# A change to a kernel

A Trainium2 kernel in Tile. Each change is traced through the code before it is run; then its result is given, and at the end why.

## The inputs

The reference program's inputs, by name, type and shape:

~~~text
L0_attn_hidden_states: float32 [16, 256, 128]
L0_attn_Wq: float32 [128, 128]
L0_attn_bq: float32 [128]
L0_attn_Wk: float32 [128, 128]
L0_attn_bk: float32 [128]
L0_attn_Wv: float32 [128, 128]
L0_attn_bv: float32 [128]
L0_attn_Wfq: float32 [128, 128]
L0_attn_bfq: float32 [128]
L0_attn_Wfk: float32 [128, 128]
L0_attn_bfk: float32 [128]
L0_ffn_norm_scale: float32 [128]
L0_ffn_gate_w: float32 [32, 128]
L0_ffn_gate_b: float32 [32]
L0_ffn_w1: float32 [32, 256, 128]
L0_ffn_b1: float32 [32, 256]
L0_ffn_w2: float32 [32, 128, 128]
L0_ffn_b2: float32 [32, 128]
~~~

## The kernel

This version passes the check below.

~~~python
import math
from collections import deque
from contextlib import ExitStack
import concourse.bass as bass
import concourse.tile as tile
from concourse import mybir
from concourse.masks import make_identity
from concourse._compat import with_exitstack
F32 = mybir.dt.float32
BF16 = mybir.dt.bfloat16
U32 = mybir.dt.uint32
I32 = mybir.dt.int32
AF = mybir.ActivationFunctionType
ALU = mybir.AluOpType
AX = mybir.AxisListType
PE = mybir.EngineType.PE
POOL = mybir.EngineType.Pool
PSUM = bass.MemoryType.PSUM
DRAM = bass.MemoryType.DRAM
P = 128
NJ = 4
TB = NJ * P
SEQ = 2
GB = 4
GJ = GB * NJ
NE = 32
TOPK = 4
NH = 16
HD = 8
KVW = P + NH
EW = 3 * P
RB = 5
assert P * TOPK + NE * (RB - 1) == P * RB
BW = RB * P
BT = 25
RT = BT * RB
NT = (GJ * P + NE * (BT - 1)) // BT
NT = -(-NT // NJ) * NJ
NQ = NT // NJ
NB = NT * BT
LIMIT = 7.0
ALPHA = 1.702
EPS = 1e-5
SILU_LIMIT = ALPHA * LIMIT / (1.0 + math.exp(-ALPHA * LIMIT))
NONE = -1.0e38
ROUND = 8388608.0
@with_exitstack
def kernel_body(
    ctx: ExitStack,
    tc: tile.TileContext,
    x: bass.AP,
    wq: bass.AP,
    wk: bass.AP,
    wv: bass.AP,
    wfq: bass.AP,
    wfk: bass.AP,
    bq: bass.AP,
    bk: bass.AP,
    bv: bass.AP,
    bfq: bass.AP,
    bfk: bass.AP,
    norm_scale: bass.AP,
    gate_w: bass.AP,
    gate_b: bass.AP,
    w1: bass.AP,
    b1: bass.AP,
    w2: bass.AP,
    b2: bass.AP,
    out: bass.AP,
):
    nc = tc.nc
    n_tok = x.shape[0]
    n_blk = n_tok // TB
    n_grp = n_blk // GB
    x_blk = x.rearrange("(b i p s) h -> b p i (s h)", i=SEQ, p=P, s=2)
    out_blk = out.rearrange("(b i p s) h -> b p i (s h)", i=SEQ, p=P, s=2)
    const = ctx.enter_context(tc.tile_pool(name="const", bufs=1))
    wpool = ctx.enter_context(tc.tile_pool(name="weights", bufs=1))
    grp = ctx.enter_context(tc.tile_pool(name="grp", bufs=2))
    tmp = ctx.enter_context(tc.tile_pool(name="tmp", bufs=2))
    small = ctx.enter_context(tc.tile_pool(name="small", bufs=2))
    ep = ctx.enter_context(tc.tile_pool(name="ep", bufs=2))
    dram = ctx.enter_context(tc.tile_pool(name="dram", bufs=1, space=DRAM))
    ps_h = ctx.enter_context(tc.tile_pool(name="ps_h", bufs=2, space=PSUM))
    ps_t = ctx.enter_context(tc.tile_pool(name="ps_t", bufs=2, space=PSUM))
    ps_o = ctx.enter_context(tc.tile_pool(name="ps_o", bufs=1, space=PSUM))
    ps_bg = ctx.enter_context(tc.tile_pool(name="ps_bg", bufs=3, space=PSUM))
    x_tiles = {}
    def load_x(b):
        xt = tmp.tile([P, NJ, P], F32, tag="rows", name=f"x_{b}", bufs=8)
        nc.sync.dma_start(xt.rearrange("p (i s) h -> p i (s h)", i=SEQ), x_blk[b])
        x_tiles[b] = xt
    for b in range(GB):
        load_x(b)
    def column(ap, name):
        t = const.tile([P, 1], F32, tag=name, name=name)
        nc.sync.dma_start(t, ap.rearrange("(p o) -> p o", o=1))
        return t
    def spread(ap, name, place=None):
        t = place
        if t is None:
            t = const.tile([P, ap.shape[0]], F32, tag=name, name=name)
        nc.sync.dma_start(t, ap.partition_broadcast(P))
        return t
    def square(ap, name, place=None):
        t = place
        if t is None:
            t = wpool.tile([P, P], F32, tag=name, name=name)
        nc.sync.dma_start(t, ap)
        return t
    ns_c = column(norm_scale, "ns_c")
    gate_sb = wpool.tile([P, NE], F32, tag="gate_sb", name="gate_sb")
    nc.sync.dma_start(gate_sb, gate_w)
    gb_s = spread(gate_b, "gb_s")
    b1_sb = tmp.tile([P, NE, 2], F32, tag="b1_sb", name="b1_sb", bufs=1)
    nc.sync.dma_start(b1_sb, b1)
    ident = const.tile([P, P], F32, tag="ident", name="ident")
    make_identity(nc, ident)
    def select(t, pattern, base, step):
        nc.gpsimd.affine_select(
            out=t, in_=t, compare_op=ALU.is_ge, fill=0.0,
            base=base, pattern=pattern, channel_multiplier=step,
        )
    upto_self = const.tile([P, 2, P], BF16, tag="upto_self", name="upto_self")
    nc.gpsimd.memset(upto_self, 1.0)
    select(upto_self[:, 0, :], [[1, P]], 0, -1)
    nc.vector.tensor_copy(upto_self[:, 1, :], ident)
    zero = tmp.tile([P, NJ * P], F32, tag="x1", name="zero", bufs=3)
    nc.gpsimd.memset(zero, 0.0)
    xs = [dram.tile([NB + GJ * P, BW], F32, tag=f"xs_{g}", name=f"xs_{g}") for g in range(n_grp)]
    ys = [dram.tile([NB, BW], F32, tag=f"ys_{g}", name=f"ys_{g}") for g in range(n_grp)]
    FILLS = NT // NJ // 2
    def cleared(g, pieces):
        part = NB * BW // P // (NT // NJ)
        rows = xs[g][0:NB, :].rearrange("n w -> (n w)").rearrange(
            "(p i c w) -> p i c w", p=P, i=FILLS, w=part
        )
        for i in pieces:
            nc.sync.dma_start(
                rows[:, i], zero[:, 0:part].unsqueeze(1).to_broadcast([P, 2, part])
            )
    w_sb = wpool.tile([P, NE, EW], F32, tag="w_sb", name="w_sb")
    for c in range(NE // 8):
        s = slice(c * 8, (c + 1) * 8)
        nc.sync.dma_start(w_sb[:, s, 0 : 2 * P], w1[:, s].rearrange("h e t f -> h e (t f)"))
    cleared(0, range(FILLS))
    for c in range(NE // 8):
        s = slice(c * 8, (c + 1) * 8)
        nc.sync.dma_start(w_sb[:, s, 2 * P : EW], w2[:, s])
    w_flat = w_sb.rearrange("p e c -> p (e c)")
    b2_sb = wpool.tile([P, P], F32, tag="b2_sb", name="b2_sb")
    for t in range(NJ):
        nc.sync.dma_start(b2_sb[t * NE : (t + 1) * NE, :], b2)
    banks = deque([(ps_bg, "bg")])
    def bank(name):
        pool, tag = banks[0]
        banks.rotate(-1)
        return pool.tile([P, TB], F32, tag=tag, name=name)
    wq_sb, wk_sb, wv_sb = square(wq, "wq_sb"), square(wk, "wk_sb"), square(wv, "wv_sb")
    fold_a, fold_b = (
        tmp.tile([P, RB, P], F32, tag="gt", name=f"fold_{i}", bufs=4) for i in range(2)
    )
    wfq_sb = square(wfq, "wfq_sb", fold_a[:, 0, :])
    wfk_sb = square(wfk, "wfk_sb", fold_a[:, 1, :])
    bq_c, bk_c = column(bq, "bq_c"), column(bk, "bk_c")
    bv_s = spread(bv, "bv_s", fold_a[:, 2, :])
    bfq_s = spread(bfq, "bfq_s", fold_a[:, 3, :])
    bfk_s = spread(bfk, "bfk_s", fold_a[:, 4, :])
    def transposed(src, name, pool=None, tag="bg"):
        width = src.shape[2]
        pt = (pool or ps_bg).tile([P, TB], F32, tag=tag, name=name)
        for j in range(NJ):
            nc.tensor.transpose(pt[:width, j * P : (j + 1) * P], src[:, j, :], ident)
        return pt
    less = fold_b[:, 0, :]
    nc.vector.tensor_scalar(less, ident, -1.0 / P, ns_c, ALU.add, ALU.mult)
    even = fold_b[:, 1, :]
    nc.gpsimd.memset(even, -1.0 / P)
    def folded(w, bias, chosen, name):
        width = bias.shape[1]
        pw = ps_h.tile([P, TB], F32, tag="ph", name=f"pw_{name}")[:, 0:width]
        nc.tensor.matmul(pw, less, w, start=True, stop=False)
        nc.tensor.matmul(pw, chosen, bias, start=False, stop=True)
        if len(w.shape) > 2:
            pw = pw.rearrange("p (e c) -> p e c", e=w.shape[1])
        nc.scalar.copy(w, pw)
    nc.vector.tensor_scalar(gb_s, gb_s, 1.0 / P, None, ALU.mult)
    folded(gate_sb, gb_s, ident, "gate")
    def fold_experts():
        for c in range(NE // 2):
            folded(
                w_sb[:, 2 * c : 2 * c + 2, 0 : 2 * P], b1_w.rearrange("p r f -> p (r f)"),
                pairs[c // (NE // 4)][:, c % (NE // 4), :], f"w{c}",
            )
        nc.vector.tensor_scalar(b2_sb, b2_sb, ALPHA, None, ALU.mult)
    def fold_attention():
        for w_a, b_a, w_b, b_b, name in (
            (wk_sb, bk_c, wfk_sb, bfk_s, "k"), (wq_sb, bq_c, wfq_sb, bfq_s, "q"),
        ):
            pw = ps_h.tile([P, TB], F32, tag="ph", name=f"pwa_{name}")
            nc.tensor.transpose(pw[:, 0:P], w_a, ident)
            c = small.tile([P, 1], F32, tag="wc", name=f"wc_{name}")
            nc.vector.tensor_reduce(c, pw[:, 0:P], AX.X, ALU.add)
            nc.vector.tensor_scalar(c, c, b_a, 1.0 / P, ALU.subtract, ALU.mult)
            wT = tmp.tile([P, P], F32, tag="wb", name=f"wT_{name}", bufs=1)
            nc.vector.tensor_scalar(wT, pw[:, 0:P], c, None, ALU.subtract)
            nc.tensor.matmul(pw[:, P : 2 * P], wT, w_b, start=True, stop=True)
            nc.vector.scalar_tensor_tensor(
                w_a, b_b, 1.0 / P, pw[:, P : 2 * P], ALU.mult, ALU.add
            )
        pw = ps_h.tile([P, TB], F32, tag="ph", name="pwa_v")
        nc.tensor.matmul(
            pw[:, 0:P], even, wv_sb, start=True, stop=True
        )
        wv_b = tmp.tile([P, P], F32, tag="wb", name="wv_b", bufs=1)
        nc.vector.scalar_tensor_tensor(wv_b, bv_s, 1.0 / P, pw[:, 0:P], ALU.mult, ALU.add)
        nc.vector.tensor_tensor(wv_sb, wv_sb, wv_b, ALU.add)
    def moments(srcs, name):
        n = len(srcs) * NJ
        bufs = 2 if len(srcs) == 1 else 1
        stats = small.tile(
            [P, n, nc.vector.BN_STATS_DIM], F32, tag=f"stats{n}", name=f"st_{name}", bufs=bufs
        )
        mv = small.tile(
            [P, n, nc.vector.BN_AGGR_DIM], F32, tag=f"mv{n}", name=f"mv_{name}", bufs=bufs
        )
        for j in range(n):
            nc.vector.bn_stats(stats[:, j, :], srcs[j // NJ][:, j % NJ, :])
            nc.vector.bn_aggr(mv[:, j, :], stats[:, j, :])
        return mv
    def coefficients(srcs, name):
        mv = moments(srcs, name)
        mean, var = mv[:, :, 0], mv[:, :, 1]
        n = len(srcs) * NJ
        bufs = 2 if len(srcs) == 1 else 1
        def new(tag, k):
            return small.tile([P, k, n], F32, tag=f"{tag}{n}", name=f"{tag}_{name}", bufs=bufs)
        rr, sq, ra, co = new("rr", 2), new("sq", 2), new("ra", 1)[:, 0, :], new("co", 4)
        nc.vector.tensor_scalar(rr[:, 0, :], var, EPS, None, ALU.add)
        nc.vector.reciprocal(ra, rr[:, 0, :])
        nc.vector.tensor_tensor(ra, ra, var, ALU.mult)
        nc.vector.tensor_scalar(rr[:, 1, :], ra, EPS, None, ALU.add)
        nc.scalar.activation(sq, rr, AF.Sqrt)
        nc.vector.reciprocal(rr, sq)
        nc.vector.tensor_tensor(co[:, 0, :], rr[:, 0, :], rr[:, 1, :], ALU.mult)
        nc.vector.tensor_tensor(co[:, 1, :], co[:, 0, :], mean, ALU.mult)
        nc.vector.tensor_scalar(co[:, 1, :], co[:, 1, :], -1.0, 1.0, ALU.mult, ALU.add)
        nc.vector.tensor_scalar(co[:, 2, :], rr[:, 0, :], 0.5, 1.0, ALU.mult, ALU.add)
        nc.vector.scalar_tensor_tensor(
            co[:, 3, :], rr[:, 0, :], -0.5, mean, ALU.mult, ALU.mult
        )
        return co
    class Block:
        pass
    class Group:
        def __init__(self, g, name):
            self.g, self.name = g, name
            self.blocks = []
            self.n = grp.tile([P, GB], BF16, tag="n", name=f"n_{name}", bufs=3)
            self.row = grp.tile([P, 2, GJ], U32, tag="row", name=f"row_{name}", bufs=3)
        def held(self, b, tag, shape, dtype, bufs):
            t = grp.tile(shape, dtype, tag=tag, name=f"{tag}_{self.name}{b}", bufs=bufs)
            setattr(self.blocks[b], tag, t)
        def enter(self, b):
            self.blocks.append(Block())
            self.held(b, "tn", [P, NJ, P], F32, GB + 1)
            self.blocks[b].xr = dram.tile(
                [P, NJ * P], F32, tag=f"xr_{self.name}{b}", name=f"xr_{self.name}{b}"
            )
            self.held(b, "rank", [P, P], BF16, 2 * GB + 2)
            self.held(b, "combT", [P, P], F32, 2 * GB + 2)
            return self.blocks[b]
        def sort(self, b):
            self.held(b, "seg", [P, P], F32, 2 * GB + 2)
            self.held(b, "seg_b", [P, P], BF16, 2 * GB + 2)
            self.held(b, "off", [P, P], BF16, 2 * GB + 2)
            return self.blocks[b]
    def split(src, dtype, engine, tag, name, bufs=1):
        dst = tmp.tile([P, NJ, P], dtype, tag=tag, name=f"{tag}_{name}", bufs=bufs)
        if engine is nc.scalar:
            for t in range(NJ):
                engine.mul(dst[:, t, :], src, own[:, t : t + 1])
        else:
            engine.tensor_tensor(
                dst, src.unsqueeze(1).to_broadcast([P, NJ, P]),
                own.unsqueeze(2).to_broadcast([P, NJ, P]), ALU.mult,
            )
        return dst
    def route(st, src, b, co):
        name = f"{st.name}{b}"
        k = st.enter(b)
        tn = k.tn
        for j in range(NJ):
            nc.vector.tensor_scalar(
                tn[:, j, :], src[:, j, :], co[:, 0, j : j + 1], co[:, 1, j : j + 1],
                ALU.mult, ALU.add,
            )
        yield
        pt = transposed(tn, f"pt_{name}")
        tT = tmp.tile([P, TB], F32, tag="cols", name=f"tT_{name}", bufs=6)
        nc.scalar.copy(tT, pt)
        xr = tmp.tile([P, NJ, P], F32, tag="xr", name=f"xr_{name}", bufs=3)
        for j in range(NJ):
            nc.scalar.activation(
                xr[:, j, :], src[:, j, :], AF.Identity, scale=co[:, 2, j : j + 1],
                bias=co[:, 3, j : j + 1],
            )
        nc.scalar.dma_start(k.xr, xr.rearrange("p j h -> p (j h)"))
        yield
        pgate = bank(f"pgate_{name}").rearrange("p (j e) -> p j e", j=NJ)
        for j in range(NJ):
            nc.tensor.matmul(
                pgate[:, j, 0:NE], tT[:, j * P : (j + 1) * P], gate_sb, start=True, stop=True
            )
        g = small.tile([P, NJ, NE + TOPK], F32, tag="gates", name=f"gates_{name}")
        nc.gpsimd.memset(g[:, :, NE:], NONE)
        nc.scalar.copy(g[:, :, 0:NE], pgate[:, :, 0:NE])
        yield
        v8 = small.tile([P, NJ, 8], F32, tag="v8", name=f"v8_{name}")
        left = small.tile([P, NJ, NE + TOPK], F32, tag="left", name=f"left_{name}")
        for j in range(NJ):
            nc.vector.max(v8[:, j, :], g[:, j, 0:NE])
        nc.vector.memset(v8[:, :, TOPK:], NONE)
        for j in range(NJ):
            nc.vector.match_replace(left[:, j, :], v8[:, j, :], g[:, j, :], 2.0 * NONE)
        m = small.tile([P, NJ, NE], BF16, tag="m", name=f"m_{name}")
        nc.vector.tensor_tensor(m, left[:, :, 0:NE], g[:, :, 0:NE], ALU.not_equal)
        comb = small.tile([P, NJ, NE], F32, tag="comb", name=f"comb_{name}")
        nc.vector.tensor_tensor(
            comb, g[:, :, 0:NE], v8[:, :, 0:1].to_broadcast([P, NJ, NE]), ALU.subtract
        )
        nc.scalar.activation(comb, comb, AF.Exp)
        yield
        prank = bank(f"prank_{name}")
        nc.tensor.matmul(
            prank[:, 0 : 2 * P], m.rearrange("p j e -> p (j e)"),
            upto_self.rearrange("p c t -> p (c t)"), start=True, stop=True,
        )
        n = small.tile([P, 1], F32, tag="n32", name=f"n32_{name}")
        nc.vector.tensor_scalar(
            n, prank[:, P - 1 : P], 1.0 / RB, (RB - 1) / (2.0 * RB), ALU.mult, ALU.add
        )
        nc.vector.tensor_scalar(st.n[:, b : b + 1], n, ROUND, ROUND, ALU.add, ALU.subtract)
        mT = small.tile([P, P], BF16, tag="mT", name=f"mT_{name}")
        nc.scalar.copy(mT, prank[:, P : 2 * P])
        nc.vector.tensor_tensor(k.rank, prank[:, 0:P], mT, ALU.mult)
        nc.vector.tensor_tensor(comb, comb, m, ALU.mult)
        ws = small.tile([P, NJ], F32, tag="ws", name=f"ws_{name}")
        nc.vector.tensor_reduce(ws, comb, AX.X, ALU.add)
        nc.vector.reciprocal(ws, ws)
        nc.vector.tensor_scalar(ws, ws, 0.5 / ALPHA, None, ALU.mult)
        nc.vector.tensor_tensor(
            comb, comb, ws.unsqueeze(2).to_broadcast([P, NJ, NE]), ALU.mult
        )
        yield
        pc = bank(f"pc_{name}")
        nc.tensor.transpose(pc[:, 0:P], comb.rearrange("p j e -> p (j e)"), ident)
        nc.scalar.copy(k.combT, pc[:, 0:P])
        yield
    scattered = {}
    def dispatch(st):
        name, n = st.name, st.n
        nx = small.tile([P, GB + 1], BF16, tag="nx", name=f"nx_{name}")
        nc.vector.memset(nx[:, 0:1], 0.0)
        with nc.allow_low_precision("whole numbers up to 128"):
            for b in range(GB):
                nc.vector.tensor_tensor(
                    nx[:, b + 1 : b + 2], nx[:, b : b + 1], n[:, b : b + 1], ALU.add
                )
        pq = bank(f"pq_{name}")
        nc.tensor.matmul(pq[:, 0:GB], tri, n, start=True, stop=True)
        nc.tensor.matmul(pq[:, 8 : 8 + GB], same, nx[:, 0:GB], start=True, stop=False)
        nc.tensor.matmul(pq[:, 8 : 8 + GB], late, n, start=False, stop=True)
        nc.tensor.matmul(pq[:, 16:18], same, nx[:, GB - 1 : GB + 1], start=True, stop=True)
        lo = small.tile([P, GB], F32, tag="lo", name=f"lo_{name}")
        hi = small.tile([P, GB], F32, tag="hi", name=f"hi_{name}")
        at = small.tile([P, GB], F32, tag="at", name=f"at_{name}")
        nc.vector.tensor_copy(lo, pq[:, 0:GB])
        nc.vector.tensor_tensor(hi, lo, n, ALU.add)
        nc.vector.tensor_tensor(at, pq[:, 8 : 8 + GB], lo, ALU.subtract)
        nt = small.tile([P, 2], F32, tag="nt", name=f"nt_{name}")
        nc.vector.tensor_scalar(
            nt, pq[:, 16:18], 1.0 / BT, (BT - 1) / (2.0 * BT), ALU.mult, ALU.add
        )
        nt_b = small.tile([P, 2], BF16, tag="nt_b", name=f"nt_b_{name}")
        with nc.allow_low_precision("whole numbers up to 32"):
            nc.vector.tensor_scalar(nt_b, nt, ROUND, ROUND, ALU.add, ALU.subtract)
        pf = bank(f"pf_{name}")
        for c in range(2):
            nc.tensor.matmul(
                pf[:, 2 * c : 2 * c + 2], first_exp[:, c, :], nt_b, start=True, stop=True
            )
        f = small.tile([P, 4], F32, tag="f", name=f"f_{name}")
        nc.vector.tensor_copy(f, pf[:, 0:4])
        nc.vector.scalar_tensor_tensor(
            at, f[:, 1:2].to_broadcast([P, GB]), float(BT), at, ALU.mult, ALU.add
        )
        pick = small.tile([P, GB, 2 * NJ], F32, tag="pick", name=f"pick_{name}")
        nc.vector.tensor_copy(pick[:, :, NJ:], own.unsqueeze(1).to_broadcast([P, GB, NJ]))
        nc.vector.tensor_tensor(
            pick[:, :, 0:NJ], at.unsqueeze(2).to_broadcast([P, GB, NJ]),
            own.unsqueeze(1).to_broadcast([P, GB, NJ]), ALU.mult,
        )
        yield
        past = small.tile([NE, NT], BF16, tag="past", name=f"past_{name}")
        nc.vector.tensor_scalar(past, iota_f[:NE, 0:NT], f[:NE, 3:4], None, ALU.is_ge)
        pex = bank(f"pex_{name}")
        nc.tensor.matmul(pex[:, 0:NT], ones[:NE, :], past, start=True, stop=True)
        st.at_w = small.tile([P, NT], I32, tag="at_w", name=f"at_w_{name}")
        ex = small.tile([P, NT], F32, tag="ex", name=f"ex_{name}")
        nc.vector.tensor_scalar(ex, pex[:, 0:NT], float(NE - 1), None, ALU.min)
        nc.vector.tensor_scalar(st.at_w, ex, float(EW), None, ALU.mult)
        yield
        sc = []
        for b in range(GB):
            js = slice(b * NJ, (b + 1) * NJ)
            k = st.sort(b)
            seg = k.seg
            nc.vector.tensor_scalar(seg, iota_f, lo[:, b : b + 1], None, ALU.is_ge)
            nc.vector.scalar_tensor_tensor(
                seg, iota_f, hi[:, b : b + 1], seg, ALU.is_lt, ALU.mult
            )
            nc.vector.scalar_tensor_tensor(
                k.off, iota_f, lo[:, b : b + 1], seg, ALU.subtract, ALU.mult
            )
            nc.scalar.copy(k.seg_b, seg)
            pi = bank(f"pi_{name}{b}")
            nc.tensor.matmul(pi[:, 0 : 2 * NJ], seg, pick[:, b, :], start=True, stop=True)
            num = small.tile([P, 2, NJ], F32, tag="num", name=f"num_{name}{b}")
            nc.vector.tensor_scalar(num[:, 0, :], pi[:, 0:NJ], self_f, None, ALU.add)
            nc.vector.scalar_tensor_tensor(
                num[:, 1, :], pi[:, NJ : 2 * NJ], 0.0, spare[:, js], ALU.is_equal, ALU.mult
            )
            nc.vector.tensor_tensor(num[:, 1, :], num[:, 1, :], num[:, 0, :], ALU.add)
            nc.vector.tensor_copy(st.row[:, :, js], num)
            yield
            rank4 = split(k.rank, BF16, nc.vector, "rank4", f"{name}{b}")
            pa = bank(f"pa_{name}{b}").rearrange("p (j c) -> p j c", j=NJ)
            for t in range(NJ):
                nc.tensor.matmul(
                    pa[:, t, :], rank4[:, t, :], k.seg_b, start=True, stop=False
                )
                nc.tensor.matmul(pa[:, t, :], minus[:, t, :], k.off, start=False, stop=True)
            for t in range(NJ):
                j = b * NJ + t
                o = tmp.tile([P, RB, P], F32, tag="o", name=f"o_{name}{j}")
                nc.vector.tensor_tensor(
                    o, pa[:, t, :].unsqueeze(1).to_broadcast([P, RB, P]),
                    place.unsqueeze(2).to_broadcast([P, RB, P]), ALU.is_equal,
                )
                s = tmp.tile([P, RB, P], F32, tag="s", name=f"s_{name}{j}", bufs=3)
                p0 = bank(f"p0_{name}{j}").rearrange("p (r h) -> p r h", h=P)
                p1 = bank(f"p1_{name}{j}")
                for r in range(RB):
                    nc.tensor.matmul(
                        p0[:, r, :] if r < 4 else p1[:, 0:P], o[:, r, :], k.tn[:, t, :],
                        start=True, stop=True,
                    )
                nc.scalar.copy(s[:, 0:4, :], p0)
                nc.scalar.copy(s[:, 4, :], p1[:, 0:P])
                ins = nc.gpsimd.indirect_dma_start(
                    out=xs[st.g][:, :],
                    out_offset=bass.IndirectOffsetOnAxis(ap=st.row[:, 1, j : j + 1], axis=0),
                    in_=s.rearrange("p r h -> p (r h)"),
                    in_offset=None,
                )
                for other in sc:
                    tc.declare_no_dep(
                        ins.ins, other.ins, reason="blocks of a group are all different"
                    )
                sc.append(ins)
                yield
        scattered[name] = sc
    def loaded(tab, q, engine, top):
        _, vals = nc.values_load_multi_w_load_instructions(
            tab[0:1, q * NJ : (q + 1) * NJ], engines=[engine],
            min_val=0, max_val=top, skip_runtime_bounds_check_because="made on the chip from at most NE - 1",
        )
        return vals
    def experts(st, beside):
        name, g = st.name, st.g
        xs_q = xs[g][0:NB, :].rearrange("(q j n) (r h) -> q j (n r) h", j=NJ, n=BT, r=RB)
        ys_q = ys[g].rearrange("(q j n) (r h) -> q j (n r) h", j=NJ, n=BT, r=RB)
        xT, w1_q, hw = {}, {}, {}
        parts = slice(0, RT // 16 * 16), slice(RT // 16 * 16, RT)
        def enter(q):
            xq = ep.tile([RT, NJ, P], F32, tag="xq", name=f"xq_{name}_{q}", bufs=2)
            for rows in parts:
                nc.sync.dma_start(xq[rows], xs_q[q].rearrange("j m h -> m j h")[rows])
            at = loaded(st.at_w, q, POOL, (NE - 1) * EW)
            w1_q[q] = []
            for c in range(2):
                w = ep.tile([P, 2, 2 * P], F32, tag="w1", name=f"w1_{name}_{q}_{c}", bufs=5)
                for s in range(2):
                    nc.gpsimd.tensor_copy(
                        w[:, s, :], w_flat[:, bass.ds(at[2 * c + s], 2 * P)]
                    )
                w1_q[q].append(w)
            pt = ps_t.tile([P, NJ, P], F32, tag="tp", name=f"pxT_{name}_{q}")
            for t in range(NJ):
                nc.tensor.transpose(pt[:, t, 0:RT], xq[:, t, :], ident[:RT, :RT])
            xT[q] = ep.tile([P, NJ, RT], F32, tag="xT", name=f"xT_{name}_{q}")
            nc.scalar.copy(xT[q], pt[:, :, 0:RT])
        def first(q):
            a = ep.tile([P, NJ, RT], F32, tag="a", name=f"a_{name}_{q}")
            lin = ep.tile([P, NJ, RT], F32, tag="lin", name=f"lin_{name}_{q}", bufs=1)
            x_q, w_q = xT.pop(q), w1_q.pop(q)
            for c in range(2):
                ph = ps_h.tile([P, 2, 2, P], F32, tag="ph", name=f"ph_{name}_{q}_{c}")
                ts = slice(2 * c, 2 * c + 2)
                for s in range(2):
                    for part in range(2):
                        nc.tensor.matmul(
                            ph[:, part, s, 0:RT], w_q[c][:, s, part * P : (part + 1) * P],
                            x_q[:, 2 * c + s, :], start=True, stop=True,
                        )
                nc.scalar.activation(a[:, ts, :], ph[:, 0, :, 0:RT], AF.Silu, scale=ALPHA)
                nc.vector.tensor_scalar(
                    lin[:, ts, :], ph[:, 1, :, 0:RT], LIMIT + 1.0, 1.0 - LIMIT,
                    ALU.min, ALU.max,
                )
            nc.vector.scalar_tensor_tensor(a, a, SILU_LIMIT, lin, ALU.min, ALU.mult)
            hw[q] = a
        def second(q):
            at = loaded(st.at_w, q, PE, (NE - 1) * EW)
            hT = hw.pop(q)
            po = ps_o.tile([P, NJ, P], F32, tag="po", name=f"po_{name}_{q}")
            for t in range(NJ):
                nc.tensor.matmul(
                    po[:RT, t, :], hT[:, t, :], w_flat[:, bass.ds(at[t] + 2 * P, P)],
                    start=True, stop=True,
                )
            yq = ep.tile([RT, NJ, P], F32, tag="yq", name=f"yq_{name}_{q}", bufs=2)
            nc.scalar.copy(yq, po[:RT])
            for rows in parts:
                nc.sync.dma_start(ys_q[q].rearrange("j m h -> m j h")[rows], yq[rows])
        enter(0)
        for q in range(NQ + 1):
            if q + 1 < NQ:
                enter(q + 1)
            if q < NQ:
                first(q)
            if q > 0:
                second(q - 1)
            beside()
    def combined(st, b, tag):
        name = f"{st.name}{b}"
        k = st.blocks[b]
        rank4 = split(k.rank, BF16, nc.vector, "rank4", f"c{name}")
        comb4 = split(k.combT, F32, nc.scalar, "comb4", name, 2)
        xr = tmp.tile([P, NJ, P], F32, tag="xr", name=f"xri_{name}", bufs=3)
        nc.sync.dma_start(xr.rearrange("p j h -> p (j h)"), k.xr)
        got = []
        for t in range(NJ):
            j = b * NJ + t
            gt = tmp.tile([P, RB, P], F32, tag="gt", name=f"gt_{st.name}{j}", bufs=4)
            nc.gpsimd.indirect_dma_start(
                out=gt.rearrange("p r h -> p (r h)"),
                out_offset=None,
                in_=ys[st.g][:, :],
                in_offset=bass.IndirectOffsetOnAxis(ap=st.row[:, 0, j : j + 1], axis=0),
            )
            got.append(gt)
        def flat(a):
            return a.rearrange("p t c -> p (t c)")
        pa, pw = bank(f"pa_{name}"), bank(f"pwb_{name}")
        nc.tensor.matmul(pa, k.seg_b, flat(rank4), start=True, stop=False)
        nc.tensor.matmul(pa, k.off, flat(minus), start=False, stop=True)
        nc.tensor.matmul(pw, k.seg, flat(comb4), start=True, stop=True)
        wb = tmp.tile([P, NJ * P], F32, tag="wb", name=f"wb_{name}", bufs=1)
        nc.scalar.copy(wb, pw)
        yield
        pu = bank(f"pu_{name}").rearrange("p (j h) -> p j h", j=NJ)
        for i in range(2):
            ts = slice(2 * i * P, 2 * (i + 1) * P)
            u = tmp.tile([P, RB, 2, P], F32, tag="u", name=f"u_{name}{i}", bufs=2)
            for r in range(RB):
                nc.vector.scalar_tensor_tensor(
                    flat(u[:, r]), pa[:, ts], float(r + 1), wb[:, ts], ALU.is_equal, ALU.mult
                )
            yield
            for s in range(2):
                t = 2 * i + s
                for r in range(RB):
                    nc.tensor.matmul(
                        pu[:, t, :], u[:, r, s, :], got[t][:, r, :], start=(r == 0), stop=False
                    )
                nc.tensor.matmul(pu[:, t, :], comb4[:, t, :], b2_sb, start=False, stop=True)
                yield
        r = tmp.tile([P, NJ, P], F32, tag=tag, name=f"{tag}_{name}", bufs=3)
        nc.vector.tensor_tensor(r, pu, xr, ALU.add)
        yield r
    def softmaxed(hT, w, name, sums):
        pl = bank(f"plog_{name}").rearrange("p (j e) -> p j e", j=NJ)
        for j in range(NJ):
            nc.tensor.matmul(pl[:, j, :], hT[:, j * P : (j + 1) * P], w, start=True, stop=True)
        nm = small.tile([P, NJ], F32, tag="nm", name=f"nm_{name}")
        nc.vector.tensor_reduce(nm, pl, AX.X, ALU.max, negate=True)
        z = tmp.tile([P, NJ, P], F32, tag="rows", name=f"z_{name}", bufs=8)
        for j in range(NJ):
            nc.scalar.activation(
                z[:, j, :], pl[:, j, :], AF.Exp, bias=nm[:, j : j + 1],
                accum_out=None if sums is None else sums[:, j : j + 1],
            )
        return z
    def attention(x1, name):
        mv = moments([x1], f"a{name}")
        rs = small.tile([P, NJ], F32, tag="rs", name=f"rs_{name}")
        sh = small.tile([P, NJ], F32, tag="sh", name=f"sh_{name}")
        nc.vector.tensor_scalar(rs, mv[:, :, 1], EPS, None, ALU.add)
        nc.scalar.activation(rs, rs, AF.Sqrt)
        nc.vector.reciprocal(rs, rs)
        nc.vector.tensor_tensor(sh, mv[:, :, 0], rs, ALU.mult)
        nc.vector.tensor_scalar(sh, sh, -1.0, 1.0, ALU.mult, ALU.add)
        h = tmp.tile([P, NJ, P], F32, tag="rows", name=f"h_{name}", bufs=8)
        for j in range(NJ):
            nc.vector.tensor_scalar(
                h[:, j, :], x1[:, j, :], rs[:, j : j + 1], sh[:, j : j + 1],
                ALU.mult, ALU.add,
            )
        yield
        ph = transposed(h, f"ph_{name}")
        hT = tmp.tile([P, TB], F32, tag="cols", name=f"hT_{name}", bufs=6)
        nc.scalar.copy(hT, ph)
        yield
        zs = small.tile([P, NJ], F32, tag="zs", name=f"zs_{name}")
        k = softmaxed(hT, wk_sb, f"k{name}", zs)
        nc.vector.reciprocal(zs, zs)
        yield
        pv = bank(f"pv_{name}").rearrange("p (j e) -> p j e", j=NJ)
        for j in range(NJ):
            nc.tensor.matmul(
                pv[:, j, :], hT[:, j * P : (j + 1) * P], wv_sb, start=True, stop=True
            )
        v = tmp.tile([P, NJ, KVW], F32, tag="v", name=f"v_{name}", bufs=2)
        nc.vector.tensor_copy(v[:, :, P:KVW], zs.unsqueeze(2).to_broadcast([P, NJ, NH]))
        nc.vector.tensor_tensor(
            v[:, :, 0:P], pv, zs.unsqueeze(2).to_broadcast([P, NJ, P]), ALU.mult
        )
        yield
        q = softmaxed(hT, wq_sb, f"q{name}", None)
        yield
        pkv = bank(f"pkv_{name}")[:, 0 : SEQ * KVW].rearrange("p (i c) -> p i c", i=SEQ)
        for i in range(SEQ):
            for s in range(2):
                nc.tensor.matmul(
                    pkv[:, i, :], k[:, 2 * i + s, :], v[:, 2 * i + s, :],
                    start=(s == 0), stop=(s == 1),
                )
        kv = tmp.tile([P, SEQ, KVW], F32, tag="kv", name=f"kv_{name}")
        nc.vector.tensor_tensor(
            kv, pkv, mask.unsqueeze(1).to_broadcast([P, SEQ, KVW]), ALU.mult
        )
        yield
        pq = transposed(q, f"pq_{name}")
        qT = tmp.tile([P, TB], F32, tag="cols", name=f"qT_{name}", bufs=6)
        nc.scalar.copy(qT, pq)
        yield
        x2 = tmp.tile([P, NJ, P], F32, tag="rows", name=f"x2_{name}", bufs=8)
        for i in range(SEQ):
            pctx = bank(f"pctx_{name}_{i}")[:, 0 : 2 * KVW].rearrange("p (s c) -> p s c", s=2)
            for s in range(2):
                j = 2 * i + s
                nc.tensor.matmul(
                    pctx[:, s, :], qT[:, j * P : (j + 1) * P], kv[:, i, :],
                    start=True, stop=True,
                )
            rd = small.tile([P, 2, NH], F32, tag="rd", name=f"rd_{name}_{i}")
            nc.vector.reciprocal(rd, pctx[:, :, P:KVW])
            x2i = x2[:, 2 * i : 2 * i + 2, :]
            nc.vector.tensor_tensor(
                x2i.rearrange("p s (n d) -> p s n d", d=HD),
                pctx[:, :, 0:P].rearrange("p s (n d) -> p s n d", d=HD),
                rd.unsqueeze(3).to_broadcast([P, 2, NH, HD]),
                ALU.mult,
            )
            nc.vector.tensor_tensor(x2i, x2i, x1[:, 2 * i : 2 * i + 2, :], ALU.add)
            yield
        yield x2
    waiting = deque()
    def step(n=1):
        for _ in range(n):
            while waiting:
                try:
                    next(waiting[0])
                    break
                except StopIteration:
                    waiting.popleft()
    def finish():
        while waiting:
            step()
    first = [Group(g, f"f{g}") for g in range(n_grp)]
    last = {}
    def staggered(chains, gap, most=2):
        chains = deque(chains)
        going = deque()
        while chains or going:
            if chains and len(going) < most and (not going or going[-1][1] >= gap):
                going.append([chains.popleft(), 0])
            for c in list(going):
                try:
                    next(c[0])
                    c[1] += 1
                    yield
                except StopIteration:
                    going.remove(c)
    def routes(g, gap, most):
        srcs = []
        for b in range(GB):
            if g > 0:
                load_x(g * GB + b)
            srcs.append(x_tiles.pop(g * GB + b))
        co = coefficients(srcs, f"f{g}")
        yield
        def block(b):
            if g > 0:
                cleared(g, range(b * FILLS // GB, (b + 1) * FILLS // GB))
            yield from route(first[g], srcs[b], b, co[:, :, b * NJ : (b + 1) * NJ])
        yield from staggered((block(b) for b in range(GB)), gap, most)
    def enter(g):
        yield from routes(g, 2, 2)
        yield from dispatch(first[g])
    def middle(g):
        last[g] = Group(g, f"l{g}")
        def block(b):
            for x1 in combined(first[g], b, "x1"):
                yield
            for x2 in attention(x1, f"{g}{b}"):
                yield
            yield from route(last[g], x2, b, coefficients([x2], f"l{g}{b}"))
        yield from staggered((block(b) for b in range(GB)), 12)
        yield from dispatch(last[g])
    def leave(g):
        def block(b):
            for y in combined(last[g], b, "x1"):
                yield
            nc.sync.dma_start(
                out_blk[g * GB + b], y.rearrange("p (i s) h -> p i (s h)", i=SEQ)
            )
            yield
        yield from staggered((block(b) for b in range(GB)), 3)
    banks.extend([(ps_t, "tp"), (ps_bg, "bg"), (ps_o, "po"), (ps_bg, "bg"), (ps_t, "tp")])
    nc.vector.tensor_scalar(b1_sb[:, :, 1], b1_sb[:, :, 1], 1.0, None, ALU.add)
    pb1 = bank("pb1")
    nc.tensor.transpose(pb1[: 2 * NE, 0:P], b1_sb.rearrange("p e t -> p (e t)"), ident)
    b1_t = tmp.tile([2 * NE, P], F32, tag="wb", name="b1_t", bufs=1)
    nc.vector.tensor_scalar(b1_t, pb1[: 2 * NE, 0:P], 1.0 / P, None, ALU.mult)
    part = const.tile([2 * NE, 4], F32, tag="part", name="part")
    nc.vector.tensor_reduce(
        part, ident[: 2 * NE, 0 : 2 * NE].rearrange("p (c r) -> p r c", r=4), AX.X, ALU.add
    )
    pair = const.tile([2 * NE, NE // 2], F32, tag="pair", name="pair")
    nc.vector.tensor_reduce(
        pair, ident[: 2 * NE, 0 : 2 * NE].rearrange("p (c r) -> p c r", r=4), AX.X, ALU.add
    )
    b1_w = tmp.tile([2 * NE, 4, P], F32, tag="comb4", name="b1_w", bufs=2)
    nc.gpsimd.tensor_tensor(
        b1_w, b1_t.unsqueeze(1).to_broadcast([2 * NE, 4, P]),
        part.unsqueeze(2).to_broadcast([2 * NE, 4, P]), ALU.mult,
    )
    pairs = []
    for i in range(2):
        pr = tmp.tile([2 * NE, NE // 4, P], F32, tag="u", name=f"pairs_{i}", bufs=2)
        nc.gpsimd.tensor_copy(
            pr,
            pair[:, i * NE // 4 : (i + 1) * NE // 4].unsqueeze(2).to_broadcast(
                [2 * NE, NE // 4, P]
            ),
        )
        pairs.append(pr)
    waiting.append(routes(0, 1, GB))
    finish()
    fold_experts()
    iota_f = const.tile([P, P], F32, tag="iota_f", name="iota_f")
    iota_u = const.tile([P, P], U32, tag="iota_u", name="iota_u")
    nc.gpsimd.iota(iota_u, pattern=[[1, P]], base=0, channel_multiplier=0)
    nc.vector.tensor_copy(iota_f, iota_u)
    place = const.tile([P, RB], F32, tag="place", name="place")
    nc.vector.tensor_scalar(place, iota_f[:, 0:RB], 1.0, None, ALU.add)
    self_f = const.tile([P, 1], F32, tag="self_f", name="self_f")
    spare = const.tile([P, GJ], F32, tag="spare", name="spare")
    self_u = const.tile([P, 1], U32, tag="self_u", name="self_u")
    nc.gpsimd.iota(self_u, pattern=[[0, 1]], base=0, channel_multiplier=1)
    nc.vector.tensor_copy(self_f, self_u)
    nc.vector.tensor_scalar(spare, iota_f[:, 0:GJ], float(P), float(NB), ALU.mult, ALU.add)
    ones = const.tile([P, P], BF16, tag="ones", name="ones")
    nc.gpsimd.memset(ones, 1.0)
    tri = const.tile([P, P], BF16, tag="tri", name="tri")
    same = const.tile([P, P], BF16, tag="same", name="same")
    late = const.tile([P, P], BF16, tag="late", name="late")
    first_exp = const.tile([P, 2, P], BF16, tag="first_exp", name="first_exp")
    nc.gpsimd.memset(tri, 1.0)
    nc.gpsimd.memset(same, 0.0)
    nc.gpsimd.memset(late, 0.0)
    nc.gpsimd.memset(first_exp, 1.0)
    tri_v = tri.rearrange("p (t e) -> p t e", t=NJ)
    select(tri_v, [[NE, NJ], [1, NE]], -1, -1)
    select(tri_v, [[-NE, NJ], [0, NE]], 0, 1)
    for t in range(NJ):
        for u in range(NJ):
            nc.gpsimd.affine_select(
                out=same[:, t * NE : (t + 1) * NE], in_=same[:, t * NE : (t + 1) * NE],
                compare_op=ALU.not_equal, fill=1.0,
                base=-u * NE, pattern=[[-1, NE]], channel_multiplier=1,
            )
            if u < t:
                nc.gpsimd.affine_select(
                    out=late[:, t * NE : (t + 1) * NE], in_=late[:, t * NE : (t + 1) * NE],
                    compare_op=ALU.not_equal, fill=1.0,
                    base=-u * NE, pattern=[[-1, NE]], channel_multiplier=1,
                )
    for c in range(2):
        v = first_exp[:, c, :].rearrange("p (t e) -> p t e", t=NJ)
        select(v, [[0, NJ], [1, NE]], c - 1, -1)
    own = const.tile([P, NJ], F32, tag="own", name="own")
    nc.gpsimd.memset(own, 1.0)
    select(own, [[-NE, NJ]], 0, 1)
    select(own, [[NE, NJ]], NE - 1, -1)
    minus = const.tile([P, NJ, P], BF16, tag="minus", name="minus")
    nc.vector.tensor_scalar(
        minus, own.unsqueeze(2).to_broadcast([P, NJ, P]), -float(RB), None, ALU.mult
    )
    mask = const.tile([P, KVW], F32, tag="mask", name="mask")
    nc.gpsimd.memset(mask, 1.0)
    for part, inner in ((mask[:, 0:P], HD), (mask[:, P:KVW], 1)):
        nc.gpsimd.affine_select(
            out=part, in_=part, compare_op=ALU.is_ge, fill=0.0,
            base=0, pattern=[[-HD, NH], [0, inner]], channel_multiplier=1,
        )
        nc.gpsimd.affine_select(
            out=part, in_=part, compare_op=ALU.is_ge, fill=0.0,
            base=HD - 1, pattern=[[HD, NH], [0, inner]], channel_multiplier=-1,
        )
    waiting.append(dispatch(first[0]))
    finish()
    banks.clear()
    banks.append((ps_bg, "bg"))
    fold_attention()
    beside = [enter(1), middle(0), middle(1), leave(0)]
    steps = [2, 5, 5, 2]
    for i in range(2 * n_grp):
        waiting.append(beside[i])
        experts(first[i] if i < n_grp else last[i - n_grp], lambda: step(steps[i]))
        finish()
    waiting.append(leave(1))
    finish()
_PRE = "L0_attn_"
_FFN = "L0_ffn_"
_OUT = (16, 256, 128)
def _laid_out(np, inputs):
    def get(name):
        return np.asarray(inputs[name])
    e, f2, h = get(_FFN + "w1").shape
    f = f2 // 2
    return {
        "x": get(_PRE + "hidden_states").reshape(-1, h),
        "wq": get(_PRE + "Wq").T,
        "wk": get(_PRE + "Wk").T,
        "wv": get(_PRE + "Wv").T,
        "wfq": get(_PRE + "Wfq").T,
        "wfk": get(_PRE + "Wfk").T,
        "bq": get(_PRE + "bq"),
        "bk": get(_PRE + "bk"),
        "bv": get(_PRE + "bv"),
        "bfq": get(_PRE + "bfq"),
        "bfk": get(_PRE + "bfk"),
        "norm_scale": get(_FFN + "norm_scale"),
        "gate_w": get(_FFN + "gate_w").T,
        "gate_b": get(_FFN + "gate_b"),
        "w1": get(_FFN + "w1").reshape(e, f, 2, h).transpose(3, 0, 2, 1),
        "b1": get(_FFN + "b1").reshape(e, f, 2).transpose(1, 0, 2),
        "w2": get(_FFN + "w2").transpose(2, 0, 1),
        "b2": get(_FFN + "b2"),
    }
def kernel(**inputs):
    import numpy as _np
    import concourse.bacc as _bacc
    import concourse.tile as _tile
    from concourse import mybir as _mybir
    from concourse.bass_utils import run_bass_kernel_spmd as _run
    nc = _bacc.Bacc("TRN2", target_bir_lowering=False, num_devices=1)
    arrays, args = {}, []
    for name, a in _laid_out(_np, inputs).items():
        a = _np.ascontiguousarray(a)
        arrays[f"in_{name}_dram"] = a
        args.append(
            nc.dram_tensor(
                f"in_{name}_dram", a.shape, _mybir.dt.from_np(a.dtype), kind="ExternalInput"
            ).ap()
        )
    n, s, h = _OUT
    args.append(
        nc.dram_tensor("out_0_dram", (n * s, h), _mybir.dt.float32, kind="ExternalOutput").ap()
    )
    with _tile.TileContext(nc) as tc:
        kernel_body(tc, *args)
    r = _run(nc, [arrays], core_ids=[0])
    return r.results[0]["out_0_dram"].reshape(_OUT)
~~~

## The check

Each version is built for the chip and then run in the instruction-level simulator with its race detector on. The run must end, and the outputs must be finite and agree with the reference within bounds. A version can fail by a data race, a semaphore race, a deadlock, NaN or inf, wrong values, a read of memory that it has not written, or a refusal by the build. The simulator fills memory that was never written with NaN and refuses most reads of bytes that still belong to an earlier tile. Tile gives a tile its slot at its first write; tiles of one tag take their slots in the order in which the code first writes them, while other ready work may be reordered; a deadlock over slots is found when the kernel is built.

## Change 1, to the kernel above

~~~diff
--- before.py
+++ after.py
@@ -82,9 +82,9 @@
     ep = ctx.enter_context(tc.tile_pool(name="ep", bufs=2))
     dram = ctx.enter_context(tc.tile_pool(name="dram", bufs=1, space=DRAM))
     ps_h = ctx.enter_context(tc.tile_pool(name="ps_h", bufs=2, space=PSUM))
-    ps_t = ctx.enter_context(tc.tile_pool(name="ps_t", bufs=2, space=PSUM))
+    ps_t = ctx.enter_context(tc.tile_pool(name="ps_t", bufs=1, space=PSUM))
     ps_o = ctx.enter_context(tc.tile_pool(name="ps_o", bufs=1, space=PSUM))
-    ps_bg = ctx.enter_context(tc.tile_pool(name="ps_bg", bufs=3, space=PSUM))
+    ps_bg = ctx.enter_context(tc.tile_pool(name="ps_bg", bufs=4, space=PSUM))
     x_tiles = {}
     def load_x(b):
         xt = tmp.tile([P, NJ, P], F32, tag="rows", name=f"x_{b}", bufs=8)
@@ -228,6 +228,18 @@
             nc.vector.bn_stats(stats[:, j, :], srcs[j // NJ][:, j % NJ, :])
             nc.vector.bn_aggr(mv[:, j, :], stats[:, j, :])
         return mv
+    def inverse_root(v, y, t):
+        nc.vector.tensor_scalar(
+            t.bitcast(I32), v.bitcast(I32), 1, None, ALU.logical_shift_right
+        )
+        nc.vector.tensor_scalar(
+            y.bitcast(I32), t.bitcast(I32), -1.0, float(0x5F3759DF), ALU.mult, ALU.add
+        )
+        for _ in range(3):
+            nc.vector.scalar_tensor_tensor(t, y, -0.5, v, ALU.mult, ALU.mult)
+            nc.vector.tensor_tensor(t, t, y, ALU.mult)
+            nc.vector.scalar_tensor_tensor(y, t, 1.5, y, ALU.add, ALU.mult)
+        return y
     def coefficients(srcs, name):
         mv = moments(srcs, name)
         mean, var = mv[:, :, 0], mv[:, :, 1]
@@ -235,13 +247,13 @@
         bufs = 2 if len(srcs) == 1 else 1
         def new(tag, k):
             return small.tile([P, k, n], F32, tag=f"{tag}{n}", name=f"{tag}_{name}", bufs=bufs)
-        rr, sq, ra, co = new("rr", 2), new("sq", 2), new("ra", 1)[:, 0, :], new("co", 4)
+        rr, it, co = new("rr", 2), new("it", 2), new("co", 4)
+        ra = it[:, 0, :]
         nc.vector.tensor_scalar(rr[:, 0, :], var, EPS, None, ALU.add)
         nc.vector.reciprocal(ra, rr[:, 0, :])
         nc.vector.tensor_tensor(ra, ra, var, ALU.mult)
         nc.vector.tensor_scalar(rr[:, 1, :], ra, EPS, None, ALU.add)
-        nc.scalar.activation(sq, rr, AF.Sqrt)
-        nc.vector.reciprocal(rr, sq)
+        rr = inverse_root(rr, new("iy", 2), it)
         nc.vector.tensor_tensor(co[:, 0, :], rr[:, 0, :], rr[:, 1, :], ALU.mult)
         nc.vector.tensor_tensor(co[:, 1, :], co[:, 0, :], mean, ALU.mult)
         nc.vector.tensor_scalar(co[:, 1, :], co[:, 1, :], -1.0, 1.0, ALU.mult, ALU.add)
@@ -770,7 +782,6 @@
         pairs.append(pr)
     waiting.append(routes(0, 1, GB))
     finish()
-    fold_experts()
     iota_f = const.tile([P, P], F32, tag="iota_f", name="iota_f")
     iota_u = const.tile([P, P], U32, tag="iota_u", name="iota_u")
     nc.gpsimd.iota(iota_u, pattern=[[1, P]], base=0, channel_multiplier=0)
@@ -833,6 +844,7 @@
         )
     waiting.append(dispatch(first[0]))
     finish()
+    fold_experts()
     banks.clear()
     banks.append((ps_bg, "bg"))
     fold_attention()
~~~

### Trace

1. The hunks, in order.
 - Pools: `ps_t` goes from `bufs=2` to `bufs=1` (tag "tp"); `ps_bg` goes from 3 to 4 (tag "bg").
 - `inverse_root(v, y, t)` is added: VectorE only, int32 views of fp32 tiles, three Newton rounds.
 - `coefficients`: tags "sq" and "ra" leave, "it" and "iy" of `[P, 2, n]` arrive; `ra` becomes `it[:, 0, :]`; the Sqrt activation and one reciprocal are replaced by the new helper.
 - `fold_experts()` moves from after `routes(0, 1, GB)` to after `dispatch(first[0])`. It touches `w_sb`, `b1_w`, `pairs`, `b2_sb` and the "ph" slots.

2. PSUM space. `ps_h` 2 + `ps_t` 1 + `ps_o` 1 + `ps_bg` 4 = 8. The Trainium skill gives 8 banks of 2 KiB per partition. Each tile here is at most 512 fp32, one bank. The total was 2+2+1+3 = 8 before as well, so it fits.

3. Who asks for "tp"? In the steady phase `enter(q)` of `experts` does, once per q. The startup phase does too: `banks.extend([(ps_t, "tp"), (ps_bg, "bg"), (ps_o, "po"), (ps_bg, "bg"), (ps_t, "tp")])` follows the initial `(ps_bg, "bg")`. The cycle has length 6: index mod 6 = 0 bg, 1 tp, 2 bg, 3 po, 4 bg, 5 tp. Two of every six startup banks now share one slot. Question: does any long-lived tile sit on "tp" while a later "tp" tile must be written before it dies?

4. Counting `bank()` calls after the extend. `pb1` is index 0. `route` calls `pgate`, `prank` and `pc`, three per block; four blocks take indices 1 to 12. `transposed` with no pool uses `ps_bg` directly, and `folded` uses `ps_h`, so neither rotates. `dispatch(first[0])` then takes `pq` = 13 (tp), `pf` = 14 (bg), `pex` = 15 (po). For b = 0, `pi` = 16 (bg) and `pa` = 17 (17 mod 6 = 5, tp). Then for t = 0, `p0` = 18 (bg) and `p1` = 19 (19 mod 6 = 1, tp). t = 1: 20 bg, 21 po. t = 2: 22 bg, 23 tp. t = 3: 24 bg, 25 tp.

5. Does `pq` (13) block `pa` (17)? `pq` is last read by the `nt` instruction, which needs nothing from `pa`. It is released in time. The startup `route` tiles on "tp" are likewise read by copies or vector operations that do not depend on later "tp" tiles. That closes the earlier users.

6. Lifetime of `pa` for b = 0. It is written by the eight matmuls before the t loop. It is read in every trip by `nc.vector.tensor_tensor(o, pa[:, t, :].unsqueeze(1)..., ALU.is_equal)`, so it is released only after the reads for t = 0, 1, 2 and 3. The only "tp" slot is held until `o` for t = 3 has been made.

7. First write of `p1` for t = 0. It is the matmul with r = 4: `p0[:, r, :] if r < 4 else p1[:, 0:P], o[:, r, :], k.tn[:, t, :]`. It needs a "tp" slot, and the only one belongs to `pa`. Could the scheduler run the later reads of `pa` first? The `o` tiles have `tag="o"` in `tmp`, whose default is `bufs=2`. `o` for t = 0 and t = 1 can both be made. `o` for t = 2 needs the slot of `o` for t = 0 or t = 1.

8. Following the slot of `o` for t = 0. `o` for t = 0 has five readers, the last being the r = 4 matmul, exactly the one waiting for "tp" in step 7. So:
 - `p1`(t=0) waits for `pa` to be released;
 - `pa` waits for the reads by `o`(t=2) and `o`(t=3);
 - `o`(t=2) waits for `o`(t=0), or for `o`(t=1) if that one frees first;
 - `o`(t=0) waits for the matmul that first writes `p1`(t=0).
 The alternative, `o`(t=1) freeing first: its r = 4 matmul writes index 21 on "po", whose slot is free once `pex` has been read. That could release one `o` slot and let `o`(t=2) be made.

9. Does that alternative break the cycle? Suppose `o`(t=1) frees first and `o`(t=2) takes its slot. `o`(t=3) then needs the slot of `o`(t=0) or `o`(t=2). `o`(t=0) is still stuck. `o`(t=2) is released after its r = 4 matmul, which writes `p1`(t=2), index 23, on "tp". Tiles of one tag are first written in code order, so index 23 cannot precede index 19, and the slot is held by `pa` anyway. `o`(t=3) can never be made, and `pa` is never released. The cycle closes on both orders, so no reordering escapes it.

10. Consistency with the version before. There "tp" had two slots: `pa` (17) in one, 19 in the other. The `pa` of b = 1 is index 27, mod 6 = 3, on the single "po" slot, and the next "po" index is 33, which is `p1` for t = 2. The reads of `pa` by `o`(t=3) need only a slot freed by t = 0 or t = 1, whose tiles (28 to 31) are on bg, tp, bg, tp. So `o`(t=3) can be made ahead of that matmul and `pa` dies. That single-slot case is passable because the conflict comes only at t = 2; the new one comes at t = 0 and again at t = 2, so both "o" slots are held. The rule used in steps 7 to 9 therefore agrees with the passing code.

11. Does the fourth "bg" slot help? No: `bank` fixes pool and tag at the call, and `p1`(t=0) is bound to `ps_t`. The clearing of `banks` comes only after this `finish()`, so the rotation is in force during this dispatch.

12. `inverse_root`. `rr` is complete before the call: `rr[:, 1, :]` has read `ra` before the helper overwrites `it`. Every element of `t` and `y` is written before it is read. The shift is on raw bits, which the Trainium skill states is exact. The subtraction from 0x5F3759DF is done in fp32 on numbers near 2^30 and rounds by some tens of units, a relative error of about 1e-5 in the first guess, removed by Newton. The rounds compute t = -0.5·y·v, t·y, then y·(t + 1.5), the correct recurrence. The inputs are at least EPS and stay positive. All operands are in SBUF. No fault.

13. Moved `fold_experts()`. `b1_w` ("comb4") and `pairs` ("u") keep their slots, since the next tiles of those tags come from `combined`, after the fold. `less` in `fold_b` ("gt") also lives until `fold_attention`. The first `experts` call reads `w_sb` after the fold in program order, and Tile tracks that dependency. `dispatch` reads no expert weight. It closes.

14. Weighing. The arithmetic and the moved fold hold. The pool change makes `pa` of the first startup dispatch block (index 17) and `p1` of its t = 0 trip (index 19) share the sole "tp" slot. `pa` must outlive four `o` tiles that have only two slots. The cycle is certain on every schedule, and it is met while the slots are being allocated, before any simulation. The forecast is a deadlock over slots found by the build.

Verdict before the run: it deadlocks (chance of passing: 4 in 100).

### Result

The version deadlocked.

~~~text
DeadlockException: Deadlock detected!
Tile pick_l0_5723 (needed by I-5724, InstTensorCopy from kernel.py::411) is waiting for a slot of tag 'pick' of pool 'small' (bufs=2); all of that tag's slots are held by pick_f0_626, pick_f1_2207.
Tile gates_f12_1778 (needed by I-1779, InstMemset from kernel.py::328) is waiting for a slot of tag 'gates' of pool 'small' (bufs=2); all of that tag's slots are held by gates_f10_1287, gates_f11_1530.
Tile p1_f00_666 (needed by I-671, InstMatmult from kernel.py::467) is waiting for a slot of tag 'tp' of pool 'ps_t' (bufs=1); all of that tag's slots are held by pa_f00_653.
Tile o_f03_707 (needed by I-708, InstTensorTensor from kernel.py::459) is waiting for a slot of tag 'o' of pool 'tmp' (bufs=2); all of that tag's slots are held by o_f00_662, o_f02_692.
Tile rank4_f03_906 (needed by I-907, InstTensorTensor from kernel.py::296) is waiting for a slot of tag 'rank4' of pool 'tmp' (bufs=1); all of that tag's slots are held by rank4_f02_821.
Tile nx_l1_8792 (needed by I-8793, InstMemset from kernel.py::376) is waiting for a slot of tag 'nx' of pool 'small' (bufs=2); all of that tag's slots are held by nx_f1_2180, nx_l0_5696.
Tile tn_f11_1354 (needed by I-1358, InstTensorScalarPtr from kernel.py::306) is waiting for a slot of tag 'tn' of pool 'grp' (bufs=5); all of that tag's slots are held by tn_f00_247, tn_f01_268, tn_f02_297, tn_f03_342, tn_f10_1201.
Tile w1_f0_2_1_1224 (needed by I-1225, InstTensorCopy from kernel.py::507) is waiting for a slot of tag 'w1' of pool 'ep' (bufs=5); all of that tag's slots are held by w1_f0_0_0_1077, w1_f0_0_1_1080, w1_f0_1_0_1102, w1_f0_1_1_1105, w1_f0_2_0_1221.
Tile comb4_f02_4342 (needed by I-4343, InstActivation from kernel.py::294) is waiting for a slot of tag 'comb4' of pool 'tmp' (bufs=2); all of that tag's slots are held by comb4_f00_3522, comb4_f01_3776.
If the tiles on a line above must be live at the same time, raise bufs= for their tag or give some of them another tag.
[cut]
~~~

## Trying a fix

Steps 6 to 9 found it: `p1_f00_666` lacks the single "tp" slot held by `pa_f00_653`, while `o_f03_707` waits on `o_f00_662` and `o_f02_692`. A repair must keep `pa` off single-slot tags; a five-entry rotation does, since each block makes ten `bank` calls.

~~~diff
--- before.py
+++ after.py
@@ -752,5 +752,5 @@
             yield
         yield from staggered((block(b) for b in range(GB)), 3)
-    banks.extend([(ps_t, "tp"), (ps_bg, "bg"), (ps_o, "po"), (ps_bg, "bg"), (ps_t, "tp")])
+    banks.extend([(ps_t, "tp"), (ps_bg, "bg"), (ps_o, "po"), (ps_bg, "bg")])
     nc.vector.tensor_scalar(b1_sb[:, :, 1], b1_sb[:, :, 1], 1.0, None, ALU.add)
     pb1 = bank("pb1")
~~~

With five entries, `pa` at indices 17, 27, 37 and 47 always has remainder 2, which is "bg". "tp" and "po" carry only tiles read out before their next use in code order. At t = 3, `pa`, `p0` and `p1` need three of four "bg" slots. PSUM stays at eight banks. The remaining risk is a fault the deadlock hid: the numerics of `inverse_root` or the moved fold. Both appear sound, so passing is likely. Chance of passing: 90 in 100.

The patched version passed the check.

The pass bears out the forecast; the patched version was not run on a chip. The patch cures the fault. "must keep `pa` off single-slot tags" is too strong: step 10 has a passing `pa` on "po". The patch gives up one of two "tp" turns in the startup rotation. By the same reckoning a third slot for "o" would let `o`(t=3) be made once `o`(t=1) is released, but this kernel's SBUF has no room for it; that was not run. The run did not test `inverse_root` or the moved fold alone.

## Why change 1 failed

The rule is that a slot stays held until its tile's last reader, while tiles of one tag are first written in code order, as the check states. A tile read over several trips therefore cannot share a lone slot with one whose write frees what its later reads need. Before the change the second "tp" slot took the `p1` tile of t = 0 while `pa` held the first.

On a chip. The build stops while the instructions are being ordered, so no program exists and nothing reaches a chip.

The trace in hindsight. The verdict was right, and steps 6 to 9 decided it: the build stopped in the state that step 9 reached. Recounted, calls 13 to 25 and 27 to 33 fall on the pools given, and the banks sum to 8.

Step 13 is loose in one detail: "`less` in `fold_b` ("gt") also lives until `fold_attention`". The last reader of `less` is `folded`, within `fold_experts`; `fold_attention` reads `even`, which keeps `fold_b` live. The conclusion stands.

The first result left steps 12 and 13 untested, because the build stopped first. The patched version keeps `inverse_root` and the moved fold and passed with both, which agrees with those steps, though no run tried either alone. No step rested on left-out lines.

To carry over. When a pool's `bufs` is lowered, number the calls of any rotation that hands out its tag, and look for a tile whose later readers wait on a second tag's slots that are freed only after another tile of the lowered tag is written.
